# A change to a kernel

A Trainium2 kernel in raw Bass for eight cores. Each change is traced through the code before it is run; then its result is given, and at the end why.

## The inputs

From the reference program:

~~~python
kernel_name = 'mk_seq_postln_d1_jaxref_2048_0b6d9c'
~~~

The reference program's inputs, by name, type and shape, before any split over the cores:

~~~text
L0_attn_x: float32 [4, 2048, 2048]
L0_attn_w_q: float32 [2048, 2048]
L0_attn_w_k: float32 [2048, 2048]
L0_attn_w_v: float32 [2048, 2048]
L0_attn_w_o: float32 [2048, 2048]
L0_attn_gate: float32 [1]
L0_attn_memories: float32 [4, 2048, 2048]
L0_attn_memory_norms: float32 [4, 2048]
L0_ffn_w_up: float32 [4096, 2048]
L0_ffn_w_down: float32 [2048, 4096]
~~~

## The kernel

This version passes the check below. Parts that the changes do not touch are left out, as marked.

~~~python
import math
import numpy as np
import ml_dtypes
from contextlib import ExitStack
import concourse.bass as bass
import concourse.mybir as mybir
from concourse.bass_utils import run_bass_kernel_spmd
F32 = mybir.dt.float32
BF16 = mybir.dt.bfloat16
F8 = mybir.dt.float8e4
ALU = mybir.AluOpType
AX = mybir.AxisListType
AF = mybir.ActivationFunctionType
BF = ml_dtypes.bfloat16
D = 2048
S = 2048
M4 = 4
DI = 4096
NCK = 16
NCI = 32
OWN = 1024
CH = 512
ATT_SCALE = float(128) ** -0.5
# ... lines 24 to 26 left out
Q_EPS = 1e-5
NB8 = 8
QUNITS = ([(oc, 0) for oc in range(4)] + [(oc, 1) for oc in range(4)]
          + [(oc, lc) for oc in range(4, NCK) for lc in (0, 1)]
          + [(oc, lc) for oc in range(NCK) for lc in (2, 3)])
# ... lines 32 to 40 stand in the diff
        return [("m", 0, ss) for ss in FIRST_MEM.get(step, [])]
# ... lines 42 to 56 stand in the diff
    xB = dt("xB", [4 * 128, NCK * CH], F32, kind="ExternalInput")
    x_own = dt("x_own", [OWN, D], F32, kind="ExternalInput")
# ... lines 59 to 64 left out
    wupB = dt("wupB", [8 * 128, NCK * CH], F32, kind="ExternalInput")
    wdnB = dt("wdnB", [4 * 128, NCI * CH], F32, kind="ExternalInput")
# ... lines 67 to 73 left out
    wup8 = dt("wup8", [8 * 128, NCK * CH], F8, kind="Internal")
    wdn8 = dt("wdn8", [4 * 128, NCI * CH], F8, kind="Internal")
    x2d = dt("x2d", [OWN, D], F32, kind="Internal")
    sigd = dt("sigd", [NCK * 128, OWN], BF16, kind="Internal")
    root = ExitStack()
    with root:
        def sem(name):
            return root.enter_context(nc.semaphore(name))
        base = (int(nc.sbuf_base) + 31) // 32 * 32
        def tile(name, parts, cols, dtype, at):
            return nc.alloc_sbuf_tensor_at(name, [parts, cols], dtype, offset=base + at)
        idb = tile("idb", 128, 128, BF16, 212544)
        onerf = tile("onerf", 1, 128, F32, 212000)
        onecf = tile("onecf", 128, 1, F32, 211968)
        gb = tile("gb", 128, 2, F32, 211680)
# ... lines 89 to 91 left out
        swpart = tile("swpart", 128, 128, F32, 210816)
        swr = tile("swr", 1, 8, F32, 210464)
        mntf = tile("mntf", 128, NCK * M4, F32, 210176)
        mntb = tile("mntb", 128, NCK * M4, BF16, 210048)
        xTb = tile("xTb", 128, NCK * S, BF16, 0)
        wq = [tile("wq%d" % i, 128, NCK * 128, BF16, (131072 if i < 8 else 32768) + 4096 * i) for i in range(NCK)]
        qT = tile("qT", 128, NCK * OWN, BF16, 98304)
# ... lines 99 to 101 left out
        sig = [tile("sig%d" % i, 128, CH, BF16, 184320 + 1024 * i) for i in range(3)]
        maskb = tile("maskb", 128, 256, BF16, 187392)
        nmax = tile("nmax", 128, 4, F32, 187904)
        den = tile("den", 128, 4, F32, 187936)
        rden = tile("rden", 128, 4, F32, 187968)
# ... lines 107 to 109 left out
        swst = [tile("swst%d" % i, 128, 1024, F32, 188416 + 4096 * i) for i in range(4)]
        rawT = tile("rawT", 4, OWN, F32, 204800)
        kw = tile("kw", 128, NCK * 256, BF16, 131072)
# ... lines 113 to 129 stand in the diff
        xq = tile("xq", 128, D, BF16, 204800)
        xqT = tile("xqT", 128, 8 * D, BF16, 65536)
        wup = [tile("wup%d" % j, 128, NCK * CH, F8, 131072 + 8192 * j if j < 6 else 98304 + 8192 * (j - 6))
               for j in range(8)]
        wdn = [tile("wdn%d" % u, 128, NCI * CH, F8, at) for u, at in enumerate((65536, 81920, 114688, 98304))]
# ... lines 135 to 137 left out
        rq = [tile("rq0", 128, 1024, BF16, 204800), tile("rq1", 128, 1024, BF16, 206848)]
        rqT = [tile("rqT%d" % ss, 128, DI, BF16, 8192 * ss) for ss in range(8)]
# ... lines 140 to 146 stand in the diff
        pm = tile("pm", 128, 16, F32, 209376)
        c8 = [tile("c8_%d" % i, 128, 8, F32, 209440 + 32 * i) for i in range(17)]
        (ve1, sd1, rs1, nb1, mx1, qs1, f1, rm2, hm2, ih2, s2c, hh2, f2, ve2, sd2, rs2, nb2) = c8
        ps_all = root.enter_context(nc.psum_tensor("ps_all", [128, 4096], F32))
        ps = [ps_all[:, i * 512:(i + 1) * 512] for i in range(8)]
        psb_all = ps_all.bitcast(BF16)
        psb = [psb_all[:, i * 1024:(i + 1) * 1024] for i in range(8)]
        v_own, s_own = sem("v_own"), sem("s_own")
        owned = {"v": 0, "s": 0}
        def vset(ins):
            owned["v"] += 1
            ins.then_inc(v_own, 1)
            nc.vector.wait_ge(v_own, owned["v"])
# ... lines 160 to 166 left out
        wq_in = [sem("wq_in%d" % i) for i in range(NCK)]
        k_in, v_in, sig_in = sem("k_in"), sem("v_in"), sem("sig_in")
        sw_in = [sem("sw_in%d" % i) for i in range(4)]
        mem_in = [sem("mem_in%d" % i) for i in range(4)]
# ... lines 171 to 185 stand in the diff
        wo_in = [sem("wo_in%d" % i) for i in range(4)]
        wu_in = [sem("wu_in%d" % i) for i in range(8)]
        wd_in = [sem("wd_in%d" % i) for i in range(4)]
        x2_in = [sem("x2_in%d" % i) for i in range(4)]
        xr_in, x2_st = [sem("xr_in0"), sem("xr_in1")], [sem("x2_st0"), sem("x2_st1")]
        out_st = [sem("out_st%d" % i) for i in range(4)]
        cell_mm, cell_ev = sem("cell_mm"), sem("cell_ev")
        l1a_v, l1_s, l1b_v, x2_s, l1c_v, mag_s, xq_v = (
            sem(n) for n in ("l1a_v", "l1_s", "l1b_v", "x2_s", "l1c_v", "mag_s", "xq_v"))
        xt_in, rt_in = sem("xt_in"), [sem("rt_in0"), sem("rt_in1")]
        s2_v, sq_s, rq_v = (sem(n) for n in ("s2_v", "sq_s", "rq_v"))
        l2a_v, l2_s, l2b_v, ob_s = (sem(n) for n in ("l2a_v", "l2_s", "l2b_v", "ob_s"))
        WO, UP, DN = 0, 32, 96
# ... lines 199 to 236 stand in the diff
                    g.dma_start(xTb[:, lc * 8192 + dq * 2048: lc * 8192 + (dq + 1) * 2048],
                                xB.ap()[lc * 128:(lc + 1) * 128, dq * 2048:(dq + 1) * 2048]
                                ).then_inc(x_in[lc] if lc else x0_in[dq], 16)
# ... lines 240 to 266 left out
                                ).then_inc(mem_in[mem_slot(k)], 16)
            def sigma(dcs):
# ... lines 269 to 278 stand in the diff
            sigma(range(8, 12))
            g.wait_ge(ac_mm, CELL["o", 55, 0] + 1)
            sigma(range(12, 16))
            g.wait_ge(ac_mm, CELL["v", 7, 15] + 1)
# ... lines 283 to 289 left out
            for ht in range(4):
                g.wait_ge(m_mm, (8 * 12, 8 * 13, 8 * 14, 8 * 14)[ht])
                if ht == 3:
                    g.wait_ge(m_ev, 24)
                for dq in range(4):
# ... lines 295 to 307 stand in the diff
                g.wait_ge(x2_s, b + 1)
                g.dma_start(x2d.ap()[b * 128:(b + 1) * 128, :], yb[b % 2][:]).then_inc(x2_st[b % 2], 16)
            for b in range(6):
# ... lines 311 to 313 left out
                g.dma_start(yb[b % 2][:], x_own.ap()[(b + 2) * 128:(b + 3) * 128, :]).then_inc(xr_in[b % 2], 16)
            keep(6)
            g.wait_ge(cell_mm, UP)
# ... lines 317 to 331 stand in the diff
                if ss >= 4:
                    g.wait_ge(out_st[ss % 4], 16)
                g.dma_start(yd[ss % 4][:], x2d.ap()[ss * 128:(ss + 1) * 128, :]).then_inc(x2_in[ss % 4], 16)
        def sync_program(sy):
            for dst, given in ((idb, identb), (onerf, onesrf), (onecf, onescf), (id4, ident4),
# ... lines 337 to 385 stand in the diff
            for i in range(4):
                sy.wait_ge(out_st[i], 32)
        def tensor_program(t):
            def raw(n):
# ... lines 390 to 397 stand in the diff
                    t.wait_ge(q_ev, n - 3)
                if lc:
                    t.wait_ge(x_in[lc], 64)
                for dc in range(NCK):
                    if n == 0 and dc % 4 == 0:
                        t.wait_ge(x0_in[dc // 4], 16)
                    mm = t.matmul(ps[n % 4][:, 0:CH], wq[oc][:, dc * 128:(dc + 1) * 128],
# ... lines 405 to 417 stand in the diff
                dst = free_cell(("k", p, n))
                for dc in range(NCK):
                    mm = t.matmul(dst[:, 0:CH], kw[:, dc * 256 + hip * 128: dc * 256 + hip * 128 + 128],
# ... lines 421 to 423 left out
            def values(p, kb):
                t.wait_ge(v_in, 16 * (p + 1))
                dst = free_cell(("v", p, kb))
                c0 = (kb // 4) * 8192 + (kb % 4) * 128
                for dc in range(NCK):
                    mm = t.matmul(dst[:, 0:256], xTb[:, c0 + dc * CH: c0 + dc * CH + 128],
                                  vw[:, dc * 256:(dc + 1) * 256], start=(dc == 0), stop=(dc == NCK - 1))
                mm.then_inc(ac_mm, 1)
# ... lines 432 to 438 stand in the diff
                    for oc in range(NCK):
                        mm = t.matmul(ps[0][0:1, 0:M4], sbarF[:, oc:oc + 1], mntf[:, oc * M4:(oc + 1) * M4],
                                      start=(oc == 0), stop=(oc == NCK - 1))
                    mm.then_inc(rel_mm, 1)
# ... lines 443 to 452 left out
            def retrieve(k, ss, dst):
                for dc in range(NCK):
                    mm = t.matmul(dst[:, 0:CH], sigT[:, dc * OWN + ss * 128: dc * OWN + (ss + 1) * 128],
                                  memt[mem_slot(k)][:, dc * CH:(dc + 1) * CH],
                                  start=(dc == 0), stop=(dc == NCK - 1))
                return mm
            def scored(step):
                p, h, j = step // 16, step // 8, step % 8
# ... lines 461 to 507 stand in the diff
                    if kind == "k":
# ... lines 509 to 511 left out
                    else:
# ... lines 513 to 531 stand in the diff
                t.wait_ge(m_ev, 32 * (oc // 4 + 1) - 8)
                if oc >= 2:
                    t.wait_ge(t_ev, oc - 1)
                for ss in range(8):
                    c0 = ss * CH + (oc % 4) * 128
# ... lines 537 to 568 left out
            for ss in range(8):
                for ht in range(4):
# ... lines 571 to 573 left out
                    if ss == 0:
                        t.wait_ge(m_ev, 120)
# ... lines 576 to 581 stand in the diff
                    c = UP + 8 * ss + j
                    dst = cell_bank(c)
# ... lines 584 to 603 left out
        def scalar_program(s):
            s.wait_ge(const_in, 112)
            s.activation(rr[0:1, 15:16], gb[0:1, 0:1], AF.Sigmoid).then_inc(g_sig, 1)
            for n in range(NQ):
                s.wait_ge(q_mm, n + 1)
                if n >= 2:
                    s.wait_ge(q_ev, n - 1)
                s.activation(qneg[n % 2][:], ps[n % 4][:, 0:CH], AF.Relu, scale=-1.0).then_inc(q_relu, 1)
                s.wait_ge(q_relu, n + 1)
                s.activation(qexp[n % 2][:], qneg[n % 2][:], AF.Exp, scale=-1.0).then_inc(q_exp, 1)
# ... lines 614 to 620 stand in the diff
                elif kind == "m":
                    s.wait_ge(ac_mm, i + 1)
                    s.activation(acc[0][:, n * CH:(n + 1) * CH], bank[:, 0:CH], AF.Copy,
                                 scale=coefb[:, n * M4:n * M4 + 1]).then_inc(ac_ev, 1)
                    return
                elif kind == "v":
                    dst, given = vv[p % 2][:, n * 256:(n + 1) * 256], bank[:, 0:256]
                elif kind == "o":
# ... lines 629 to 647 stand in the diff
            for n in range(8):
                taken(("k", 0, n))
# ... lines 650 to 661 stand in the diff
                    taken(cells.pop(0))
# ... lines 663 to 676 stand in the diff
                s.activation(sd1[:, b:b + 1], ve1[:, b:b + 1], AF.Sqrt).then_inc(l1_s, 1)
# ... lines 678 to 697 left out
        def vector_program(v):
# ... lines 699 to 724 stand in the diff
            v.wait_ge(q_ev, NQ)
            vset(v.tensor_reduce(sbarF[:], sbar[:].rearrange("p (c l) -> p c l", l=4), AX.X, ALU.add))
# ... lines 727 to 732 left out
            vset(v.reduce_max(rr[0:1, 4:5], rr[0:1, 0:M4], AX.X))
            v.tensor_single_scalar(rr[0:1, 5:9], rr[0:1, 0:M4], rr[0:1, 4:5], ALU.subtract).then_inc(rel_v, 1)
            v.wait_ge(rel_exp, 1)
# ... lines 736 to 741 stand in the diff
            vset(v.tensor_single_scalar(coefb[:], ps[3][:, 0:8 * M4], ATT_EPS, ALU.max))
            vset(v.reciprocal(coefb[:], coefb[:]))
# ... lines 744 to 750 left out
            def divided(step):
                c = step % 4
# ... lines 753 to 801 stand in the diff
                cols = slice(oc * OWN, (oc + 1) * OWN)
                v.wait_ge(t_mm, oc + 1)
                v.scalar_tensor_tensor(lsT[:, cols], psb[6 + oc % 2][:, 0:1024], gb[:, 0:1], lsT[:, cols],
                                       ALU.mult, ALU.add).then_inc(t_ev, 1)
            v.wait_ge(ac_ev, len(CELL))
            for i in range(120):
# ... lines 808 to 818 left out
                else:
                    if et:
                        v.wait_ge(t_mm, 4 * et)
                    v.scalar_tensor_tensor(mtok[:, ss * CH:(ss + 1) * CH], ps[i % 6][:, 0:CH], coef, sums,
                                           ALU.mult, ALU.add).then_inc(m_ev, 1)
                if k >= 4 and m == 0 and ss >= 2 and ss % 2 == 0:
# ... lines 825 to 833 stand in the diff
                c = WO + 4 * ss + ht
                y = yb[ss % 2][:, ht * CH:(ht + 1) * CH]
                if ht == 0:
# ... lines 837 to 871 left out
            for ss in range(8):
                for ht in range(4):
# ... lines 874 to 879 stand in the diff
                if j == 0 and ss >= 1:
                    v.wait_ge(sq_s, 4 * ss - 4)
                    v.wait_ge(x2_st[0], 64)
# ... lines 883 to 904 left out
            for ss in range(8):
                for j in range(8):
                    up_cell(ss, j)
                    if ss == 0 and j < 4:
# ... lines 909 to 914 stand in the diff
                y = yd[ss % 4][:, u * CH:(u + 1) * CH]
# ... lines 916 to 950 left out
    other = np.full((128, 128), -1e9 if h == 0 else 0.0)
    return np.concatenate([tri, other], axis=1).astype(BF)
# ... lines 953 to 963 left out
def _blocked(w, width):
    rows, cols = w.shape
    b = w.reshape(rows // 128, 128, cols // width, width).transpose(2, 1, 0, 3)
    return np.ascontiguousarray(b.reshape(cols // width * 128, rows // 128 * width))
def kernel(**inputs):
# ... lines 969 to 971 left out
    shared = {
        "wqB": _blocked(f32("L0_attn_w_q").T, 128),
        "wkB": _blocked(f32("L0_attn_w_k").T, 256),
        "wvB": _blocked(f32("L0_attn_w_v").T, 256),
        "woB": _blocked(f32("L0_attn_w_o").T, CH),
        "wupB": _blocked(f32("L0_ffn_w_up").T, CH),
# ... lines 978 to 986 left out
    for core in range(8):
        h = core % 2
# ... lines 989 to 995 stand in the diff
    outp = np.empty((4, S, D), np.float32)
    for core in range(8):
        outp[core // 2, own_rows(core % 2)] = np.asarray(res.results[core]["out"])
    return outp
~~~

## The check

Each version is built for the chip and then run in the instruction-level simulator with its race detector on. The run must end, and the outputs must be finite and agree with the reference within bounds. A version can fail by a data race, a semaphore race, a deadlock, NaN or inf, wrong values, a read of memory that it has not written, or a refusal by the build. The simulator fills memory that was never written with NaN and refuses most reads of bytes that still belong to an earlier tile.

## Change 1, to the kernel above

~~~diff
--- before.py
+++ after.py
@@ -32,9 +32,12 @@
 NQ = len(QUNITS)
 NPAIR = 8
 NSTEP = 16 * NPAIR
-MAG_Q, MAG_KV = 48, 14
-SUM_STEP, THR_STEP, PIECE_STEP, LAST_PAIR = 45, 47, 50, 112
-FIRST_MEM = {123: [0], 124: [1], 125: [2], 126: [3], 127: [4], 128: [5], 129: [6, 7]}
+MAG_Q, MAG_KV = 57, 5
+SUM_STEP, THR_STEP, PIECE_STEP = 5, 7, 10
+S_BANKS = ((0, 1), (1, 1), (2, 2), (4, 2), (0, 3), (3, 3), (0, 4), (2, 4))
+LAG = 4
+LAST_PAIR = 112
+FIRST_MEM = {123: [0], 124: [1], 125: [2], 126: [3], 127: [4], 128: [5], 129: [6], 130: [7]}
 def beside(step):
     p, t = divmod(step, 16)
     if step >= NSTEP or (t >= 8 and p == NPAIR - 1):
@@ -42,15 +45,23 @@
     return [("v", p, t), ("v", p, 8 + t)] if t < 8 else [("k", p + 1, t - 8)]
 def cell_order():
     cells = [("k", 0, n) for n in range(8)]
-    for step in range(NSTEP + 2):
+    for step in range(NSTEP + LAG):
         cells += beside(step)
-        if step % 2 and step >= 3:
-            cells.append(("o", (step - 3) // 2, 0))
+        if step % 2 and step > LAG:
+            cells.append(("o", (step - LAG - 1) // 2, 0))
         if step in (SUM_STEP, THR_STEP):
             cells.append(("w", step, 0))
     return {c: i for i, c in enumerate(cells)}
 CELL = cell_order()
-NA, NP = 30, 64
+NA, NM, NP = 48, 64, 128
+def pieces_a(step):
+    return max(0, min(NA, (step - PIECE_STEP + 1) * NA // 98))
+def pieces_m(i):
+    return NA + max(0, min(NM - NA, (i - 2) // 3))
+def mags_m(i):
+    return 64 + max(0, min(64, (i - 5) * 64 // 104))
+def pieces_u(c):
+    return NM + max(0, min(NP - NM, (c - 1) * 64 // 59))
 def build_program():
     nc = bass.Bass("TRN2", target_bir_lowering=False)
     dt = nc.dram_tensor
@@ -113,17 +124,21 @@
         vw = tile("vw", 128, NCK * 256, BF16, 139264)
         kT = [tile("kT0", 128, 2 * S, BF16, 147456), tile("kT1", 128, 2 * S, BF16, 65536)]
         vv = [tile("vv0", 128, 16 * 256, BF16, 155648), tile("vv1", 128, 16 * 256, BF16, 73728)]
-        pt = [tile("pt0", 128, 16 * 256, BF16, 81920), tile("pt1", 128, 16 * 256, BF16, 90112)]
-        pp = [tile("pp%d" % i, 128, S, BF16, 163840 + 4096 * i) for i in range(3)]
+        pt = [tile("pt%d" % i, 128, 16 * 256, BF16, at) for i, at in enumerate((81920, 90112, 176128))]
+        pp = [tile("pp%d" % i, 128, S, BF16, at) for i, at in enumerate((163840, 167936, 172032, 204800))]
         sigT = tile("sigT", 128, NCK * OWN, BF16, 131072)
         ring = (0, 16384, 32768, 188416)
         memt = [tile("mem%d" % i, 128, NCK * CH, BF16, at) for i, at in enumerate(ring)]
         acc = [tile("acc0", 128, 8 * CH, F32, 49152), tile("acc1", 128, 8 * CH, F32, 81920)]
         mtok = tile("mtok", 128, 8 * CH, BF16, 65536)
-        wstA = [tile("wstA0", 128, 2048, F32, 188416), tile("wstA1", 128, 2048, F32, 196608)]
-        wstM = [tile("wstM0", 128, 2048, F32, 163840), tile("wstM1", 128, 2048, F32, 73728)]
-        tnb = tile("tnb", 128, 2048, BF16, 176128)
-        tout = [tile("tout0", 128, 2048, F8, 180224), tile("tout1", 128, 2048, F8, 182272)]
+        staging = []
+        for at in (188416, 163840, 114688):
+            late = 8192 if at == 163840 else 12288
+            staging.append(([tile("wst0_%d" % at, 128, 1024, F32, at), tile("wst1_%d" % at, 128, 1024, F32, at + 4096)],
+                            tile("tnb_%d" % at, 128, 1024, BF16, at + late),
+                            [tile("tout0_%d" % at, 128, 1024, F8, at + late + 2048),
+                             tile("tout1_%d" % at, 128, 1024, F8, at + late + 3072)]))
+        swdn = [tile("swdn%d" % i, 128, 1024, F32, at) for i, at in enumerate((73728, 77824, 176128, 180224))]
         wos = [tile("wos%d" % i, 128, NCK * CH, BF16, 16384 * i) for i in range(4)]
         yb = [tile("yb0", 128, D, F32, 180224), tile("yb1", 128, D, F32, 188416)]
         mag = tile("mag", 128, D, F32, 196608)
@@ -140,7 +155,7 @@
         yd = [tile("yd%d" % i, 128, D, F32, 131072 + 8192 * i) for i in range(4)]
         magc = tile("magc", 128, 1, F32, 208896)
         sw4 = tile("sw4", 128, 4, F32, 208928)
-        swupb, swdnb, thrup, thrdn = (sw4[:, i:i + 1] for i in range(4))
+        swupb, thrup, swdnb, thrdn = (sw4[:, i:i + 1] for i in range(4))
         st1 = tile("st1", 128, 48, F32, 209056)
         mv1 = tile("mv1", 128, 16, F32, 209248)
         mv2 = tile("mv2", 128, 16, F32, 209312)
@@ -171,15 +186,15 @@
         q_mm, q_cp, q_ev, q_relu, q_exp, raw_mm, raw_v = (
             sem(n) for n in ("q_mm", "q_cp", "q_ev", "q_relu", "q_exp", "raw_mm", "raw_v"))
         sig_st = [sem("sig_st%d" % i) for i in range(3)]
-        s_mm, mx_v, p_s, n_v, tb_mm, pt_ev = (
-            sem(n) for n in ("s_mm", "mx_v", "p_s", "n_v", "tb_mm", "pt_ev"))
+        s_mm, mx_v, p_s, n_v = (sem(n) for n in ("s_mm", "mx_v", "p_s", "n_v"))
+        pt_in = [sem("pt_in%d" % i) for i in range(4)]
         ac_mm, ac_ev = sem("ac_mm"), sem("ac_ev")
         g_sig, g_mm, g_v, sw_red = (sem(n) for n in ("g_sig", "g_mm", "g_v", "sw_red"))
         sg_all = sem("sg_all")
         rel_mm, rel_v, rel_exp, wt_v, wt_mm = (sem(n) for n in ("rel_mm", "rel_v", "rel_exp", "wt_v", "wt_mm"))
         rawt_mm, coef_v = sem("rawt_mm"), sem("coef_v")
         m_mm, m_ev = sem("m_mm"), sem("m_ev")
-        swred_v, swsc_v = sem("swred_v"), sem("swsc_v")
+        swred_v, swsc_v, sw_mm = sem("swred_v"), sem("swsc_v"), sem("sw_mm")
         t_mm, t_ev = sem("t_mm"), sem("t_ev")
         wt_in, wt_st = [sem("wt_in0"), sem("wt_in1")], [sem("wt_st0"), sem("wt_st1")]
         th_v = sem("th_v")
@@ -199,38 +214,29 @@
         def bank_of(c):
             return 2 + c % 6
         def piece(i):
-            if i < 32:
-                j, c = divmod(i, 4)
-                return wup8, wupB, j, c * 2048
-            u, c = divmod(i - 32, 8)
-            return wdn8, wdnB, u, c * 2048
-        def pieces_m(i):
-            return NA + max(0, min(NP - NA, (NP - NA) * (i - 4) // 96))
+            if i < 64:
+                j, c = divmod(i, 8)
+                return wup8, wupB, j, c * 1024
+            u, c = divmod(i - 64, 16)
+            return wdn8, wdnB, u, c * 1024
+        def stage_of(i):
+            return staging[0 if i < NA else 1 if i < NM else 2]
         def mem_slot(k):
             return k % 4 if k else 3
         def mem_full(k):
             return 16 * 4 * len([i for i in range(k + 1) if mem_slot(i) == mem_slot(k)])
-        areas, last_in, before = [], {0: -1, 1: -1}, []
+        last_in, score_pieces = [-1] * 6, []
         for step in range(NSTEP):
-            j = step % 8
-            area = (0, 1) if j >= 4 else (step % 2,)
-            areas.append(area)
-            before.append(max(last_in[a] for a in area))
-            for a in area:
-                last_in[a] = step
+            first, number = S_BANKS[step % 8]
+            banks = range(first, first + number)
+            score_pieces.append(sorted(((b, last_in[b]) for b in banks), key=lambda it: it[1]))
+            for b in banks:
+                last_in[b] = step
         def scores(step):
-            n = 128 * (step % 8 + 1)
-            if len(areas[step]) == 2:
-                return ps_all[:, 0:2048].rearrange("p (w c) -> p w c", w=2)[:, :, 0:n]
-            a = areas[step][0] * 1024
-            return ps_all[:, a:a + 1024].rearrange("p (w c) -> p w c", w=2)[:, :, 0:n]
-        pieces_of, piece_end = [], []
-        for step in range(NSTEP):
-            blocks = 2 * (step % 8 + 1)
-            first = piece_end[-1] if piece_end else 0
-            todo = [(s0, min(s0 + 8, blocks)) for s0 in range(0, blocks, 8)]
-            pieces_of.append([(first + i, s0, s1) for i, (s0, s1) in enumerate(todo)])
-            piece_end.append(first + len(todo))
+            a = S_BANKS[step % 8][0] * CH
+            return ps_all[:, a:a + 256 * (step % 8 + 1)]
+        def own_half(cols):
+            return cols.rearrange("p (b w c) -> p b w c", w=2, c=128)[:, :, 0, :]
         def pool_program(g):
             def chunk(lc):
                 for dq in range(4):
@@ -269,10 +275,11 @@
                 for dc in dcs:
                     g.dma_start(sigT[:, dc * OWN:(dc + 1) * OWN], sigd.ap()[dc * 128:(dc + 1) * 128, :]
                                 ).then_inc(sig_in, 16)
-            g.wait_ge(th_v, NA)
+            g.wait_ge(wt_st[0], 16 * (NA // 2))
+            g.wait_ge(wt_st[1], 16 * (NA // 2))
             memory(0)
             for i in range(3):
-                g.wait_ge(sig_st[i], 16 * len(range(i, 32, 3)))
+                g.wait_ge(sig_st[i], 16 * len(range(i, NQ, 3)))
             g.wait_ge(ac_mm, CELL["k", 7, 7] + 1)
             sigma(range(0, 4))
             g.wait_ge(s_mm, LAST_PAIR)
@@ -295,13 +302,13 @@
                     g.dma_start(wos[ht][:, dq * 2048:(dq + 1) * 2048],
                                 woB.ap()[ht * 128:(ht + 1) * 128, dq * 2048:(dq + 1) * 2048]
                                 ).then_inc(wo_in[ht], 16)
-            g.wait_ge(th_v, NP)
-            g.wait_ge(wt_st[0], 16 * (NP // 2))
-            g.wait_ge(wt_st[1], 16 * (NP // 2))
+            g.wait_ge(sw_red, 128)
             for b in range(2):
                 if b:
                     g.wait_ge(m_mm, 120)
                 g.dma_start(yb[b][:], x_own.ap()[b * 128:(b + 1) * 128, :]).then_inc(xr_in[b], 16)
+            g.wait_ge(wt_st[0], 16 * (NM // 2))
+            g.wait_ge(wt_st[1], 16 * (NM // 2))
             for j in range(6):
                 g.dma_start(wup[j][:], wup8.ap()[j * 128:(j + 1) * 128, :]).then_inc(wu_in[j], 16)
             def keep(b):
@@ -317,15 +324,21 @@
             for j in (6, 7):
                 g.dma_start(wup[j][:], wup8.ap()[j * 128:(j + 1) * 128, :]).then_inc(wu_in[j], 16)
             keep(7)
+            def made(n):
+                g.wait_ge(wt_st[0], 16 * (n // 2))
+                g.wait_ge(wt_st[1], 16 * (n // 2))
             g.wait_ge(cell_mm, UP + 32)
+            made(NM + 16)
             g.dma_start(wdn[0][:], wdn8.ap()[0:128, :]).then_inc(wd_in[0], 16)
+            g.wait_ge(cell_mm, UP + 48)
+            made(NM + 24)
+            g.dma_start(wdn[1][:, 0:8192], wdn8.ap()[128:256, 0:8192]).then_inc(wd_in[1], 16)
+            made(NP)
             g.dma_start(wdn[2][:], wdn8.ap()[256:384, :]).then_inc(wd_in[2], 16)
-            g.wait_ge(cell_mm, UP + 48)
-            g.dma_start(wdn[1][:, 0:8192], wdn8.ap()[128:256, 0:8192]).then_inc(wd_in[1], 16)
+            g.wait_ge(x2_st[0], 64)
+            g.wait_ge(x2_st[1], 64)
             g.wait_ge(cell_mm, DN)
             g.dma_start(wdn[1][:, 8192:16384], wdn8.ap()[128:256, 8192:16384]).then_inc(wd_in[1], 16)
-            g.wait_ge(x2_st[0], 64)
-            g.wait_ge(x2_st[1], 64)
             g.dma_start(yd[0][:], x2d.ap()[0:128, :]).then_inc(x2_in[0], 16)
             g.dma_start(wdn[3][:], wdn8.ap()[384:512, :]).then_inc(wd_in[3], 16)
             for ss in range(1, 8):
@@ -337,49 +350,102 @@
                                (maskb, maskc), (mntf, mnB)):
                 sy.dma_start(dst[:], given.ap()).then_inc(const_in, 16)
             sy.dma_start(gb[0:1, 0:1], gate.ap()).then_inc(const_in, 16)
-            for n in range(32):
-                oc, lc = QUNITS[n]
-                sy.wait_ge(q_ev, n + 1)
-                sy.dma_start(sigd.ap()[oc * 128:(oc + 1) * 128, lc * CH:(lc + 1) * CH], sig[n % 3][:]
-                             ).then_inc(sig_st[n % 3], 16)
-            for i in range(128):
+            def fetch_magnitude(i):
                 buf = i % 4
+                if i < 64:
+                    rb, chb = divmod(i, 8)
+                    part, dst = wupB.ap()[rb * 128:(rb + 1) * 128, chb * 1024:(chb + 1) * 1024], swst[buf]
+                else:
+                    rb, chb = divmod(i - 64, 16)
+                    part, dst = wdnB.ap()[rb * 128:(rb + 1) * 128, chb * 1024:(chb + 1) * 1024], swdn[buf]
                 if i >= 4:
                     sy.wait_ge(sw_red, i - 3)
-                if i < 64:
-                    rb, chb = divmod(i, 8)
-                    part = wupB.ap()[rb * 128:(rb + 1) * 128, chb * 1024:(chb + 1) * 1024]
-                else:
-                    rb, chb = divmod(i - 64, 16)
-                    part = wdnB.ap()[rb * 128:(rb + 1) * 128, chb * 1024:(chb + 1) * 1024]
-                sy.dma_start(swst[buf][:], part).then_inc(sw_in[buf], 16)
-            sy.wait_ge(sw_red, 128)
+                sy.dma_start(dst[:], part).then_inc(sw_in[buf], 16)
+            fetched = 0
+            for n, (oc, lc) in enumerate(QUNITS):
+                sy.wait_ge(q_ev, n + 1)
+                sy.dma_start(sigd.ap()[oc * 128:(oc + 1) * 128, lc * 256:(lc + 1) * 256], own_half(sig[n % 3][:])
+                             ).then_inc(sig_st[n % 3], 16)
+                if n >= 20:
+                    while fetched < min(64, 4 + sum(1 + i % 2 for i in range(NQ - 38, n))):
+                        fetch_magnitude(fetched)
+                        fetched += 1
+            while fetched < 64:
+                fetch_magnitude(fetched)
+                fetched += 1
             def fetch(i):
                 kept, given, row, col = piece(i)
-                wst = wstA if i < NA else wstM
-                sy.dma_start(wst[i % 2][:], given.ap()[row * 128:(row + 1) * 128, col:col + 2048]
+                sy.dma_start(stage_of(i)[0][i % 2][:], given.ap()[row * 128:(row + 1) * 128, col:col + 1024]
                              ).then_inc(wt_in[i % 2], 16)
-            fetch(0)
-            fetch(1)
-            for i in range(NP):
+            def store(i):
                 kept, given, row, col = piece(i)
-                if i + 2 == NA:
-                    sy.wait_ge(n_v, NSTEP)
-                    sy.wait_ge(ac_mm, len(CELL))
                 sy.wait_ge(th_v, i + 1)
-                sy.dma_start(kept.ap()[row * 128:(row + 1) * 128, col:col + 2048], tout[i % 2][:]
+                sy.dma_start(kept.ap()[row * 128:(row + 1) * 128, col:col + 1024], stage_of(i)[2][i % 2][:]
                              ).then_inc(wt_st[i % 2], 16)
-                if i + 2 < NP:
-                    fetch(i + 2)
-            for ss in range(8):
+            def turn(step):
+                i, half = divmod(step, 2)
+                blocks = 2 * (step % 8 + 1)
+                sy.wait_ge(n_v, step + 1)
+                if i >= 3:
+                    sy.wait_ge(ac_mm, CELL["o", i - 3, 0] + 1)
+                dst = pt[i % 3][:, 0:blocks * 256].rearrange("p (c w) -> p c w", w=256)
+                sy.dma_start(dst[:, :, half * 128:(half + 1) * 128], pp[step % 4][:, 0:blocks * 128], transpose=True
+                             ).then_inc(pt_in[step % 4], 16)
+            stored = 0
+            for step in range(NSTEP + 1):
+                if step:
+                    turn(step - 1)
+                if step == THR_STEP:
+                    sy.wait_ge(sw_red, 64)
+                    fetch(0)
+                    fetch(1)
+                while stored < pieces_a(step):
+                    store(stored)
+                    if stored + 2 < NA:
+                        fetch(stored + 2)
+                    stored += 1
+            sy.wait_ge(ac_mm, len(CELL))
+            fetch(NA)
+            fetch(NA + 1)
+            for i in range(4):
+                fetch_magnitude(64 + i)
+            fetched = 68
+            for i in range(120):
+                while stored < pieces_m(i):
+                    store(stored)
+                    if stored + 2 < NM:
+                        fetch(stored + 2)
+                    stored += 1
+                while fetched < min(128, mags_m(i) + 4):
+                    fetch_magnitude(fetched)
+                    fetched += 1
+            def turn_x(ss):
                 sy.wait_ge(xq_v, ss + 1)
                 sy.dma_start(xqT[:, ss * D:(ss + 1) * D].rearrange("p (c w) -> p c w", w=128), xq[:], transpose=True
                              ).then_inc(xt_in, 16)
-            for n in range(32):
+            def turn_r(n):
                 ss, k = divmod(n, 4)
                 sy.wait_ge(rq_v, n + 1)
                 sy.dma_start(rqT[ss][:, k * 1024:(k + 1) * 1024].rearrange("p (c w) -> p c w", w=128), rq[n % 2][:],
                              transpose=True).then_inc(rt_in[n % 2], 16)
+            for ss in range(7):
+                turn_x(ss)
+            sy.wait_ge(cell_mm, UP)
+            fetch(NM)
+            fetch(NM + 1)
+            for c in range(64):
+                ss, j = divmod(c, 8)
+                if ss == 0 and j == 3:
+                    turn_x(7)
+                if ss and 1 <= j <= 4:
+                    turn_r(4 * (ss - 1) + j - 1)
+                while stored < pieces_u(c):
+                    store(stored)
+                    if stored + 2 < NP:
+                        fetch(stored + 2)
+                    stored += 1
+            for k in range(4):
+                turn_r(28 + k)
             for ss in range(8):
                 sy.wait_ge(ob_s, ss + 1)
                 sy.dma_start(out.ap()[ss * 128:(ss + 1) * 128, :], yd[ss % 4][:]).then_inc(out_st[ss % 4], 16)
@@ -390,8 +456,8 @@
                 oc, lc = QUNITS[n]
                 t.wait_ge(mn_in, 16)
                 t.wait_ge(q_ev, n + 1)
-                t.matmul(ps[6 + lc][0:M4, 0:CH], mntb[:, oc * M4:(oc + 1) * M4], sig[n % 3][:],
-                         start=(oc == 0), stop=(oc == NCK - 1)).then_inc(raw_mm, 1)
+                t.matmul(ps[4 + lc % 2][0:M4, (lc // 2) * 256:(lc // 2 + 1) * 256], mntb[:, oc * M4:(oc + 1) * M4],
+                         own_half(sig[n % 3][:]), start=(oc == 0), stop=(oc == NCK - 1)).then_inc(raw_mm, 1)
             for n, (oc, lc) in enumerate(QUNITS):
                 t.wait_ge(wq_in[oc], 16)
                 if n >= 4:
@@ -405,13 +471,13 @@
                                   xTb[:, lc * 8192 + dc * CH: lc * 8192 + (dc + 1) * CH],
                                   start=(dc == 0), stop=(dc == NCK - 1))
                 mm.then_inc(q_mm, 1)
-                if 2 <= n < 34:
+                if n >= 2:
                     raw(n - 2)
             def free_cell(cell):
                 i = CELL[cell]
                 if i >= 2:
                     t.wait_ge(ac_ev, i - 1)
-                return ps[4 + i % 2]
+                return ps[6 + i % 2]
             def keys(p, n):
                 hip, st = divmod(n, 4)
                 t.wait_ge(k_in, 16 * (p + 1))
@@ -432,7 +498,8 @@
             for n in range(8):
                 keys(0, n)
                 if n == 1:
-                    t.wait_ge(q_ev, NQ)
+                    raw(NQ - 2)
+                    raw(NQ - 1)
                     t.wait_ge(g_sig, 1)
                     t.matmul(ps[2][:, 0:1], onerf[:, :], rr[0:1, 15:16], start=True, stop=True).then_inc(g_mm, 1)
                     t.wait_ge(sg_all, 1)
@@ -461,47 +528,35 @@
                 n = 128 * (j + 1)
                 if step % 16 == 0:
                     t.wait_ge(ac_ev, CELL["k", p, 7] + 1)
-                if before[step] >= 0:
-                    t.wait_ge(p_s, before[step] + 1)
-                dst = scores(step)
+                first = S_BANKS[j][0]
                 k0 = (h % 2) * S
                 qq = qT[:, h * OWN + j * 128: h * OWN + (j + 1) * 128]
-                for w in range(2):
-                    for c0 in range(0, n, CH):
-                        c1 = min(n, c0 + CH)
-                        t.matmul(dst[:, w, c0:c1], qq, kT[p % 2][:, k0 + w * OWN + c0: k0 + w * OWN + c1],
-                                 start=True, stop=(c1 < n))
-                for w in range(2):
-                    mm = t.matmul(dst[:, w, n - 128:n], idb[:], maskb[:, w * 128:(w + 1) * 128],
-                                  start=False, stop=True)
+                for b, last in score_pieces[step]:
+                    c0 = (b - first) * CH
+                    c1 = min(c0 + CH, 2 * n)
+                    if last >= 0:
+                        t.wait_ge(p_s, last + 1)
+                    mm = t.matmul(ps[b][:, 0:c1 - c0], qq, kT[p % 2][:, k0 + c0: k0 + c1],
+                                  start=True, stop=(c1 < 2 * n))
+                    if c1 == 2 * n:
+                        mm = t.matmul(ps[b][:, c1 - c0 - 256:c1 - c0], idb[:], maskb[:], start=False, stop=True)
                 mm.then_inc(s_mm, 1)
-            def weights_turned(step):
-                n = 128 * (step % 8 + 1)
-                t.wait_ge(n_v, step + 1)
-                for b, s0, s1 in pieces_of[step]:
-                    if b >= 2:
-                        t.wait_ge(pt_ev, b - 1)
-                    for s_ in range(s0, s1):
-                        c0 = (s_ % 2) * n + (s_ // 2) * 128
-                        mm = t.transpose(psb[6 + b % 2][:, (s_ - s0) * 128:(s_ - s0 + 1) * 128],
-                                         pp[step % 3][:, c0:c0 + 128], idb[:])
-                    mm.then_inc(tb_mm, 1)
             def outputs(i):
                 h, two = divmod(i, 4)
                 p = h // 2
                 step = 2 * i + 1
-                t.wait_ge(pt_ev, piece_end[step])
+                for st in (step - 1, step):
+                    t.wait_ge(pt_in[st % 4], 16 * (st // 4 + 1))
                 t.wait_ge(ac_ev, CELL["v", p, 8 + 2 * two + 1] + 1)
                 dst = free_cell(("o", i, 0))
                 blocks = 4 * two + 4
                 for s_ in range(blocks):
-                    kb = (s_ % 2) * 8 + s_ // 2
                     c0 = 0 if s_ < blocks - 2 else 128
-                    mm = t.matmul(dst[:, c0:256], vv[p % 2][:, kb * 256 + (h % 2) * 128: kb * 256 + (h % 2) * 128 + 128],
+                    mm = t.matmul(dst[:, c0:256], vv[p % 2][:, s_ * 256 + (h % 2) * 128: s_ * 256 + (h % 2) * 128 + 128],
                                   pt[i % 2][:, s_ * 256 + c0:(s_ + 1) * 256],
                                   start=(s_ == 0), stop=(s_ == blocks - 1))
                 mm.then_inc(ac_mm, 1)
-            for step in range(NSTEP + 2):
+            for step in range(NSTEP + LAG):
                 if step < NSTEP:
                     scored(step)
                 for kind, p_, n in beside(step):
@@ -513,19 +568,16 @@
                         t.wait_ge(sig_in, 256)
                         t.wait_ge(mem_in[mem_slot(0)], mem_full(0))
                         retrieve(0, n, free_cell(("m", 0, n))).then_inc(ac_mm, 1)
-                if 1 <= step <= NSTEP:
-                    weights_turned(step - 1)
-                if step % 2 and step >= 3:
-                    outputs((step - 3) // 2)
+                if step % 2 and step > LAG:
+                    outputs((step - LAG - 1) // 2)
                 if step == SUM_STEP:
                     t.wait_ge(swred_v, 1)
                     dst = free_cell(("w", step, 0))
-                    t.matmul(dst[0:1, 0:1], pm[:, 0:1], onecf[:, 0:1], start=True, stop=True)
-                    t.matmul(dst[0:1, 1:2], pm[:, 1:2], onecf[:, 0:1], start=True, stop=True).then_inc(ac_mm, 1)
+                    t.matmul(dst[0:1, 0:1], pm[:, 0:1], onecf[:, 0:1], start=True, stop=True).then_inc(ac_mm, 1)
                 if step == THR_STEP:
                     t.wait_ge(swsc_v, 1)
                     dst = free_cell(("w", step, 0))
-                    t.matmul(dst[:, 0:4], onerf[:, :], swr[0:1, 2:6], start=True, stop=True).then_inc(ac_mm, 1)
+                    t.matmul(dst[:, 0:2], onerf[:, :], swr[0:1, 2:4], start=True, stop=True).then_inc(ac_mm, 1)
             t.wait_ge(p_s, NSTEP)
             t.wait_ge(ac_ev, len(CELL))
             def turned(oc):
@@ -576,6 +628,12 @@
                         t.wait_ge(wo_in[ht], 64)
                     cell_bank(c)
                     projected(ss, ht, range(NCK)).then_inc(cell_mm, 1)
+                    if c == 4:
+                        t.wait_ge(swred_v, 2)
+                        t.matmul(ps[0][0:1, 0:1], pm[:, 1:2], onecf[:, 0:1], start=True, stop=True).then_inc(sw_mm, 1)
+                    if c == 8:
+                        t.wait_ge(swsc_v, 2)
+                        t.matmul(ps[0][:, 0:2], onerf[:, :], swr[0:1, 6:8], start=True, stop=True).then_inc(sw_mm, 1)
             for ss in range(8):
                 t.wait_ge(xt_in, 16 * (ss + 1))
                 for j in range(8):
@@ -614,7 +672,7 @@
             def taken(cell):
                 kind, p, n = cell
                 i = CELL[cell]
-                bank = ps[4 + i % 2]
+                bank = ps[6 + i % 2]
                 if kind == "k":
                     hip, st = divmod(n, 4)
                     dst, given = kT[p % 2][:, hip * S + st * CH: hip * S + (st + 1) * CH], bank[:, 0:CH]
@@ -629,19 +687,9 @@
                     h, two = divmod(p, 4)
                     dst, given = lsT[:, h * OWN + two * 256: h * OWN + (two + 1) * 256], bank[:, 0:256]
                 if kind == "w":
-                    dst, given = (swr[0:1, 0:2], bank[0:1, 0:2]) if p == SUM_STEP else (sw4[:, 0:4], bank[:, 0:4])
+                    dst, given = (swr[0:1, 0:1], bank[0:1, 0:1]) if p == SUM_STEP else (sw4[:, 0:2], bank[:, 0:2])
                 s.wait_ge(ac_mm, i + 1)
                 s.activation(dst, given, AF.Copy).then_inc(ac_ev, 1)
-            def weights_taken(step):
-                i, half = divmod(step, 2)
-                for b, s0, s1 in pieces_of[step]:
-                    s.wait_ge(tb_mm, b + 1)
-                    if i >= 2:
-                        s.wait_ge(ac_mm, CELL["o", i - 2, 0] + 1)
-                    dst = pt[i % 2][:, s0 * 256:s1 * 256].rearrange("p (c w) -> p c w", w=256)
-                    s.activation(dst[:, :, half * 128:(half + 1) * 128],
-                                 psb[6 + b % 2][:, 0:(s1 - s0) * 128].rearrange("p (c w) -> p c w", w=128), AF.Copy
-                                 ).then_inc(pt_ev, 1)
             def rel_weights():
                 s.wait_ge(rel_v, 1)
                 s.activation(rr[0:1, 9:13], rr[0:1, 5:9], AF.Exp).then_inc(rel_exp, 1)
@@ -650,12 +698,10 @@
                 if n == 1:
                     rel_weights()
             s.wait_ge(coef_v, 8)
-            for step in range(NSTEP + 3):
+            for step in range(NSTEP + LAG + 1):
                 cells = beside(step)
-                if 2 <= step <= NSTEP + 1:
-                    weights_taken(step - 2)
-                if step % 2 == 0 and step >= 4:
-                    taken(("o", (step - 4) // 2, 0))
+                if step % 2 == 0 and step > LAG + 1:
+                    taken(("o", (step - LAG - 2) // 2, 0))
                 if step - 1 in (SUM_STEP, THR_STEP):
                     taken(("w", step - 1, 0))
                 if len(cells) == 2 and step < NSTEP:
@@ -663,14 +709,13 @@
                 if step < NSTEP:
                     n = 128 * (step % 8 + 1)
                     s.wait_ge(mx_v, step + 1)
-                    if step >= 3:
-                        s.wait_ge(tb_mm, piece_end[step - 3])
-                    s.activation(pp[step % 3][:, 0:2 * n].rearrange("p (w c) -> p w c", w=2), scores(step), AF.Exp,
+                    if step >= 4:
+                        s.wait_ge(pt_in[step % 4], 16 * (step // 4))
+                    s.activation(pp[step % 4][:, 0:2 * n], scores(step), AF.Exp,
                                  bias=nmax[:, step % 4:step % 4 + 1], accum_out=den[:, step % 4:step % 4 + 1]
                                  ).then_inc(p_s, 1)
                 for cell in cells:
                     taken(cell)
-            s.wait_ge(th_v, NP)
             for b in range(8):
                 y = yb[b % 2][:]
                 s.wait_ge(l1a_v, b + 1)
@@ -699,26 +744,21 @@
             def magnitude(i):
                 buf = i % 4
                 v.wait_ge(sw_in[buf], 16 * (i // 4 + 1))
-                v.reduce_sum(swpart[:, i:i + 1], swst[buf][:], AX.X, apply_absolute_value=True
+                v.reduce_sum(swpart[:, i:i + 1], (swst if i < 64 else swdn)[buf][:], AX.X, apply_absolute_value=True
                              ).then_inc(sw_red, 1)
             mags = 0
             for n, (oc, lc) in enumerate(QUNITS):
-                if lc < 2:
-                    v.wait_ge(q_relu, n + 1)
-                    v.tensor_single_scalar(qT[:, oc * OWN + lc * CH: oc * OWN + (lc + 1) * CH],
-                                           ps[n % 4][:, 0:CH], ATT_SCALE, ALU.mult).then_inc(q_cp, 1)
+                v.wait_ge(q_relu, n + 1)
+                v.tensor_single_scalar(
+                    qT[:, oc * OWN + lc * 256: oc * OWN + (lc + 1) * 256].rearrange("p (b c) -> p b c", c=128),
+                    own_half(ps[n % 4][:, 0:CH]), ATT_SCALE, ALU.mult).then_inc(q_cp, 1)
                 v.wait_ge(q_exp, n + 1)
                 if n >= 3:
                     v.wait_ge(q_ev, n - 2)
-                    v.wait_ge(raw_mm, min(32, n - 2))
-                    v.wait_ge(sig_st[n % 3], 16 * len(range(n % 3, min(n, 32), 3)))
+                    v.wait_ge(raw_mm, n - 2)
+                    v.wait_ge(sig_st[n % 3], 16 * (n // 3))
                 v.scalar_tensor_tensor(sig[n % 3][:], ps[n % 4][:, 0:CH], 0.0, qexp[n % 2][:], ALU.max, ALU.add,
                                        accum_out=sbar[:, oc * 4 + lc: oc * 4 + lc + 1]).then_inc(q_ev, 1)
-                if n == 34:
-                    v.wait_ge(raw_mm, 32)
-                    for lc_ in range(2):
-                        v.tensor_copy(rawT[0:M4, lc_ * CH:(lc_ + 1) * CH], ps[6 + lc_][0:M4, 0:CH]
-                                      ).then_inc(raw_v, 1)
                 for _ in range(1 + n % 2 if n >= NQ - 32 else 0):
                     magnitude(mags)
                     mags += 1
@@ -736,6 +776,10 @@
             vset(v.reduce_sum(rr[0:1, 13:14], rr[0:1, 9:13], AX.X))
             vset(v.reciprocal(rr[0:1, 14:15], rr[0:1, 13:14]))
             v.tensor_single_scalar(rr[0:1, 9:13], rr[0:1, 9:13], rr[0:1, 14:15], ALU.mult).then_inc(wt_v, 1)
+            v.wait_ge(raw_mm, NQ)
+            for half in range(2):
+                v.tensor_copy(rawT[0:M4, :].rearrange("p (k h c) -> p h k c", k=2, h=2)[:, half],
+                              ps[4 + half][0:M4, 0:CH].rearrange("p (k c) -> p k c", k=2)).then_inc(raw_v, 1)
             v.wait_ge(wt_mm, 1)
             vset(v.tensor_copy(wtilb[:], ps[1][:, 0:M4]))
             v.wait_ge(rawt_mm, 1)
@@ -753,49 +797,45 @@
                 n = 128 * (step % 8 + 1)
                 v.wait_ge(p_s, step + 1)
                 vset(v.reciprocal(rden[:, c:c + 1], den[:, c:c + 1]))
-                v.tensor_scalar(pp[step % 3][:, 0:2 * n], pp[step % 3][:, 0:2 * n], rden[:, c:c + 1], gb[:, 1:2],
+                v.tensor_scalar(pp[step % 4][:, 0:2 * n], pp[step % 4][:, 0:2 * n], rden[:, c:c + 1], gb[:, 1:2],
                                 ALU.mult, ALU.mult).then_inc(n_v, 1)
-            def mean_parts():
-                v.wait_ge(sw_red, 128)
-                vset(v.reduce_sum(pm[:, 0:1], swpart[:, 0:64], AX.X))
-                v.reduce_sum(pm[:, 1:2], swpart[:, 64:128], AX.X).then_inc(swred_v, 1)
-            def thresholds():
-                v.wait_ge(ac_ev, CELL["w", SUM_STEP, 0] + 1)
-                vset(v.tensor_scalar(swr[0:1, 2:4], swr[0:1, 0:2], 1.0 / (D * DI), Q_EPS, ALU.mult, ALU.max))
-                v.tensor_single_scalar(swr[0:1, 4:6], swr[0:1, 2:4], 0.5, ALU.mult).then_inc(swsc_v, 1)
-            def ternary_half(n):
-                i, second = divmod(n, 2)
-                thr = thrup if i < 32 else thrdn
-                wst = (wstA if i < NA else wstM)[i % 2]
-                if not second:
-                    v.wait_ge(wt_in[i % 2], 16 * (i // 2 + 1))
-                    if i:
-                        v.wait_ge(th_v, i)
-                    vset(v.tensor_scalar(tnb[:], wst[:], -1.0, thr, ALU.mult, ALU.is_gt))
-                else:
-                    if i >= 2:
-                        v.wait_ge(wt_st[i % 2], 16 * (i // 2))
-                    v.scalar_tensor_tensor(tout[i % 2][:], wst[:], thr, tnb[:],
-                                           ALU.is_gt, ALU.subtract, saturate=False).then_inc(th_v, 1)
-            halves = 0
+            def mean_parts(k):
+                v.wait_ge(sw_red, 64 * (k + 1))
+                v.reduce_sum(pm[:, k:k + 1], swpart[:, 64 * k:64 * (k + 1)], AX.X).then_inc(swred_v, 1)
+            def threshold(total, c):
+                vset(v.tensor_scalar(swr[0:1, c:c + 1], total, 1.0 / (D * DI), Q_EPS, ALU.mult, ALU.max))
+                v.tensor_single_scalar(swr[0:1, c + 1:c + 2], swr[0:1, c:c + 1], 0.5, ALU.mult).then_inc(swsc_v, 1)
+            def ternary(i):
+                thr = thrup if i < 64 else thrdn
+                wst, tnb, tout = stage_of(i)
+                v.wait_ge(wt_in[i % 2], 16 * (i // 2 + 1))
+                if i:
+                    v.wait_ge(th_v, i)
+                vset(v.tensor_scalar(tnb[:], wst[i % 2][:], -1.0, thr, ALU.mult, ALU.is_gt))
+                if i >= 2:
+                    v.wait_ge(wt_st[i % 2], 16 * (i // 2))
+                v.scalar_tensor_tensor(tout[i % 2][:], wst[i % 2][:], thr, tnb[:],
+                                       ALU.is_gt, ALU.subtract, saturate=False).then_inc(th_v, 1)
+            pieces = 0
             for step in range(NSTEP):
                 c = step % 4
                 v.wait_ge(s_mm, step + 1)
-                v.tensor_reduce(nmax[:, c:c + 1], scores(step), AX.XY, ALU.max, negate=True).then_inc(mx_v, 1)
+                v.tensor_reduce(nmax[:, c:c + 1], scores(step), AX.X, ALU.max, negate=True).then_inc(mx_v, 1)
                 if step:
                     divided(step - 1)
-                for _ in range(min(2 if step % 8 < 4 else 1, 128 - mags)):
+                if mags < 64:
                     magnitude(mags)
                     mags += 1
                 if step == SUM_STEP - 1:
-                    mean_parts()
+                    mean_parts(0)
                 if step == SUM_STEP + 1:
-                    thresholds()
+                    v.wait_ge(ac_ev, CELL["w", SUM_STEP, 0] + 1)
+                    threshold(swr[0:1, 0:1], 2)
                 if step == PIECE_STEP - 1:
                     v.wait_ge(ac_ev, CELL["w", THR_STEP, 0] + 1)
-                if step >= PIECE_STEP and halves < 2 * NA:
-                    ternary_half(halves)
-                    halves += 1
+                while pieces < pieces_a(step):
+                    ternary(pieces)
+                    pieces += 1
             divided(NSTEP - 1)
             v.memset(magc[:], MAGIC)
             def gated(oc):
@@ -825,9 +865,13 @@
                     gated(k - 4 + ss // 2 - 1)
                 if k >= 4 and m == 1 and ss == 0:
                     gated(k - 5 + 3)
-                for piece_ in range(pieces_m(i), pieces_m(i + 1)):
-                    ternary_half(2 * piece_)
-                    ternary_half(2 * piece_ + 1)
+                while pieces < pieces_m(i):
+                    ternary(pieces)
+                    pieces += 1
+                while mags < mags_m(i):
+                    magnitude(mags)
+                    mags += 1
+            mean_parts(1)
             for oc in range(12, 16):
                 gated(oc)
             def wo_cell(ss, ht):
@@ -874,6 +918,12 @@
                     wo_cell(ss, ht)
                     if ss:
                         ln1_step(ss - 1, ht)
+                    if ss == 1 and ht == 1:
+                        v.wait_ge(sw_mm, 1)
+                        threshold(ps[0][0:1, 0:1], 6)
+                    if ss == 2 and ht == 1:
+                        v.wait_ge(sw_mm, 2)
+                        vset(v.tensor_copy(sw4[:, 2:4], ps[0][:, 0:2]))
                 ln1_moments(ss)
             def up_cell(ss, j):
                 c = UP + 8 * ss + j
@@ -909,6 +959,9 @@
                         ln1_step(7, j)
                     if ss and 1 <= j <= 4:
                         r_whole(ss - 1, j - 1)
+                    while pieces < pieces_u(8 * ss + j):
+                        ternary(pieces)
+                        pieces += 1
                 r_scale(ss)
             def down_cell(ss, u):
                 c = DN + 4 * ss + u
@@ -989,7 +1042,7 @@
         own, other = own_rows(h), own_rows(1 - h)
         xb = xall[core // 2]
         in_maps.append({
-            **shared, "xB": _blocked(xb[np.concatenate([own, other])].T, CH), "x_own": f32c(xb[own]),
+            **shared, "xB": _blocked(xb[np.stack([own.reshape(8, 128), other.reshape(8, 128)], 1).reshape(-1)].T, CH), "x_own": f32c(xb[own]),
             "gate": gaten, "maskc": _mask(h), **cst,
         })
     res = run_bass_kernel_spmd(nc, in_maps, core_ids=list(range(8)))
~~~

### Trace

1. The diff, hunk by hunk.
 - Constants: MAG_Q 57, MAG_KV 5, SUM/THR/PIECE steps 5/7/10, S_BANKS, LAG 4, NA 48, NM 64, NP 128, and pieces_a/m/u and mags_m.
 - Tiles: pt gets a third buffer (176128), pp a fourth (204800), three `staging` sets, four `swdn`; the `sw4` column names are reordered.
 - Semaphores: pt_in[4] replaces tb_mm/pt_ev; sw_mm is new.
 - Helpers: 1024-column pieces, score banks, `own_half`.
 - Pool: new waits on wt_st, sig_st, sw_red; wdn loads gated by `made`.
 - Sync: sigma stores for all NQ units interleaved with magnitude fetches; transposes of pp by DMA; later fetch/store loops.
 - Tensor: raw into ps[4 + lc % 2], cells in banks 6/7, new scores, two threshold matmuls in ps[0].
 - Scalar: weights_taken removed, pp ring of 4, th_v wait removed.
 - Vector: qT from the own half, rawT copied later, mean/threshold split, ternary pieces over three phases.
 - Host: x rows interleaved own/other by 128.

2. Staging set 0. wst at 188416 and 192512, tnb 200704..202752, tout 202752..204800, all inside the four `swst` buffers (188416..204800). Could a fetch overwrite a magnitude still being read? `sy.wait_ge(sw_red, 64)` comes before `fetch(0)`; tnb and tout are written only by VectorE, after a wt_in wait that follows those fetches. Closed. `memory(0)` lands at 188416 and waits for both wt_st at 16*24, all 48 stores.

3. Staging set 1 covers 163840..176128, the old pp0..pp2. `sy.wait_ge(ac_mm, len(CELL))` precedes `fetch(NA)`, and the last `outputs` waits on pt_in, so the pp reads have landed. swdn2/3 lie on pt2, whose last reader is also an "o" cell counted by ac_mm. The pool loads wup[0..5] (131072..180224) after sw_red 128 and wt_st for NM.

4. Staging set 2 (114688..131072) is fetched after `sy.wait_ge(cell_mm, UP)`; wdn[2] takes those bytes after `made(NP)`. pieces_m(119) = 64 and pieces_u(63) = 128, so the loops reach their totals: (119-2)//3 = 39 is clamped to 16, and 62*64//59 = 67 is clamped to 64.

5. Threshold columns: `threshold(swr[0:1, 0:1], 2)` fills swr 2 and 3, broadcast to sw4 0:2 = swupb, thrup. swr 6:8 goes to sw4 2:4 = swdnb, thrdn. The new unpacking order matches.

6. Raw groups. lc 0 and 2 share bank 4 in columns 0:256 and 256:512. Does the second group's `start` clear a live sum? QUNITS finishes every lc 0/1 unit before any lc 2/3 unit, so the bits cleared belong to a finished group, whose data stays.

7. The Q phase, SyncE side. NQ is 4+4+24+32 = 64. For each n, sync waits q_ev n+1, stores sig[n % 3], then, for n >= 20, runs `while fetched < min(64, 4 + sum(1 + i % 2 for i in range(NQ - 38, n)))`. NQ - 38 = 26.
 - n = 20..26: the sum is empty, the target is 4, and fetches 0..3 issue without a sw_red wait.
 - n = 27: the sum is 1 + 26 % 2 = 1, the target is 5. `fetch_magnitude(4)` runs `sy.wait_ge(sw_red, i - 3)`, that is sw_red >= 1. Store 27 has been issued; store 28 comes after this wait in sync's own stream.

8. Who raises sw_red to 1? Only `magnitude(i)` on VectorE, with `.then_inc(sw_red, 1)`. In the Q loop it is called from `for _ in range(1 + n % 2 if n >= NQ - 32 else 0):`, a context line that the hunk leaves as it was. NQ - 32 = 32, so magnitude(0) runs only at the end of unit n = 32. From n = 32 the count is 16*1 + 16*2 = 48, the old MAG_Q; the new 57 equals 19*1 + 19*2 for a start at 26. The sync loop follows the new start, the vector loop the old one.

9. Is this only a delay? VectorE must get from n = 27 to n = 32 without further sigma stores. Its wait is `v.wait_ge(sig_st[n % 3], 16 * (n // 3))`.
 - n = 28: sig_st[1] >= 144, nine stores: 1, 4, ..., 25. Issued.
 - n = 29: sig_st[2] >= 144: 2, ..., 26. Issued.
 - n = 30: sig_st[0] >= 160: 0, 3, ..., 27, ten stores. Store 27 was issued before the blocking wait. Met.
 - n = 31: sig_st[1] >= 160: 1, 4, ..., 28, ten stores. Store 28 sits behind sync's sw_red >= 1 wait.
 So VectorE stops at n = 31 with magnitude(0) still one unit ahead.

10. Could something else break the cycle? sig_st is incremented only by the printed sync stores. sw_red is incremented in `magnitude` alone among the printed lines, and its calls outside the Q loop come after that loop in VectorE's program order. Lines left out after the Q loop may use MAG_Q, but VectorE cannot reach them. The original sync loop issued all its sigma stores before any magnitude fetch, so this coupling is new. TensorE then waits on q_ev, and ScalarE on q_mm/q_ev; neither touches the two semaphores. The cycle is closed: sync waits for sw_red 1, VectorE for sig_st[1] 160.

11. Remaining places, briefly. pp3 lies on rawT (204800..208896); ScalarE waits coef_v 8 before the step loop, after rawT is consumed. pt[i % 3] is reused after `ac_mm` of CELL["o", i - 3, 0]. With FIRST_MEM up to 130, LAG 4 gives steps to 131, and the last "o" cell (63) falls at step 131. Nothing here comes before the Q phase stall.

12. Weighing. The stall follows from counts alone and holds on every schedule, at unit 31 of the first phase, before scores, pieces or thresholds are touched. The steps that closed show no earlier race or wrong read. The forecast is a hang: SyncE waits for ever for the first magnitude sum, and VectorE for the sigma store queued behind that wait.

Verdict before the run: it deadlocks (chance of passing: 3 in 100).

### Result

The version deadlocked.

~~~text
DeadlockException: Deadlock detected!
simulate(): machine quiescent with 5 timeline(s) still parked — deadlock:
  Core 0: DVE waits for SP, SP waits for DVE.
  Core 0: DVE is stuck at I-14969 (EventSemaphore, just before kernel.py:760): sig_st1 (Sem147) is 144 and must be >= 160. SP I-534 (DMACopy, kernel.py:367) would add 16, but comes 3 instructions after I-531, where SP is stuck; 11 more instructions would add to it.
  Core 0: SP is stuck at I-531 (EventSemaphore, just before kernel.py:363): sw_red (Sem162) is 0 and must be >= 1. DVE I-14979 (TensorReduce, kernel.py:747) would add 1, but comes 10 instructions after I-14969, where DVE is stuck; 127 more instructions would add to it.
  Core 0: PE is stuck at I-2442 (EventSemaphore, just before kernel.py:459): q_ev (Sem141) is 31 and must be >= 32. DVE I-14970 (TensorScalarPtr, kernel.py:760) would add 1, but comes 1 instruction after I-14969, where DVE is stuck; 32 more instructions would add to it.
  Core 0: PL is stuck at I-231 (EventSemaphore, just before kernel.py:263): q_mm (Sem139) is 34 and must be >= 36. PE I-2462 (Matmult, kernel.py:470) would add 1, but comes 20 instructions after I-2442, where PE is stuck; 29 more instructions would add to it.
  Core 0: ACT is stuck at I-13528 (EventSemaphore, just before kernel.py:669): q_ev (Sem141) is 31 and must be >= 32. DVE I-14970 (TensorScalarPtr, kernel.py:760) would add 1, but comes 1 instruction after I-14969, where DVE is stuck; 32 more instructions would add to it.
~~~

## Trying a fix

Steps 7 to 10 found it: SP's `sw_red` is 0, needs 1; DVE's `sig_st1` is 144, needs 160. The change's SyncE sum starts at `NQ - 38`, DVE's context line at `NQ - 32`. DVE must start at 26, as `MAG_Q` 57 requires. The other printed magnitude schedules already agree.

~~~diff
--- before.py
+++ after.py
@@ -760,5 +760,5 @@
                 v.scalar_tensor_tensor(sig[n % 3][:], ps[n % 4][:, 0:CH], 0.0, qexp[n % 2][:], ALU.max, ALU.add,
                                        accum_out=sbar[:, oc * 4 + lc: oc * 4 + lc + 1]).then_inc(q_ev, 1)
-                for _ in range(1 + n % 2 if n >= NQ - 32 else 0):
+                for _ in range(1 + n % 2 if n >= NQ - 38 else 0):
                     magnitude(mags)
                     mags += 1
~~~

At unit n SyncE now asks only for sums VectorE made through unit n - 1, and store n is already issued. VectorE uses at most three sums over two units against four prefetched buffers, so both directions are covered. The Q phase gives 57 sums, 62 with `MAG_KV` if the left-out lines use it so, and steps 0 and 1 finish 64. The risk is a hidden fault in the later phases, which were rewritten widely. Chance of passing: 77 in 100.

The patched version failed with a data race.

~~~text
RaceCondition: Single-core race (core 0)
READ(pt0_98) without proper synchronization with prior op WRITE(pt0_98) that updates pt_in2 to 32, but this READ only waited on pt_in2 >= 16. The prior op is SDMA packets on HWDGE queue of SP (qSPDynamicHW) engines 0,1,2,3,4,5,6,7,8,9,10,11,12,13,14,15 (#141 on engine 0).
Prior Instruction I-737 :  SP DmaTransposeAnt out=[dt.bfloat16@pt0_98_set:[[4096, 128], [256, 14], [1, 128]]] in=[dt.bfloat16@pp2_103_set:[[2048, 128], [1, 1792]]] tile_src_rows=16 tile_src_cols=128  update:S[pt_in2]+=16
Current Instruction I-3687 :  PE Matmult out=[dt.float32@ps_all_set+3072:[[4096, 128], [1, 256]]] in=[dt.bfloat16@pt0_98_set:[[4096, 128], [1, 256]], dt.bfloat16@vv0_96_set:[[4096, 128], [1, 128]]] start_tensor_calc=True stop_tensor_calc=False tile_size=(128, 128) tile_position=(0, 0) 
~~~

### A second try, on top of the first

The first deadlock is gone and a fault it hid now shows. I-737 turns 14 blocks from `pp2` into `pt0` and raises `pt_in2` to 32: that is step 6, output pair 3, since `turn` writes `pt[i % 3]`. I-3687 is the first matmul of an output, and it still reads by the context line `pt[i % 2]`. Output 2 therefore reads `pt0` instead of `pt2`. It waits on `pt_in0` and `pt_in1` for steps 4 and 5; its `pt_in2` count of 16 comes from output 1. `turn(6)` waits only for output 0, so it races with that read, which would also take the wrong weights. The change enlarged the ring to three but left the reader at two. A stronger wait would keep the wrong tile, so the reader must index by three. The printed `pp` accesses already use four.

~~~diff
--- before.py
+++ after.py
@@ -554,5 +554,5 @@
                     c0 = 0 if s_ < blocks - 2 else 128
                     mm = t.matmul(dst[:, c0:256], vv[p % 2][:, s_ * 256 + (h % 2) * 128: s_ * 256 + (h % 2) * 128 + 128],
-                                  pt[i % 2][:, s_ * 256 + c0:(s_ + 1) * 256],
+                                  pt[i % 3][:, s_ * 256 + c0:(s_ + 1) * 256],
                                   start=(s_ == 0), stop=(s_ == blocks - 1))
                 mm.then_inc(ac_mm, 1)
~~~

Writer and reader now use one tile per output, and the waits on both `pt_in` counts cover its two steps. Reuse for output i waits for output i - 3, the tile's last reader. Values for the first two outputs of a head are covered by `free_cell`, whose wait reaches `v` 5 and `v` 7 when blocks 3 and 7 are needed. No tile or count is added. Another stale line in the memory or feed-forward phases remains the risk. Chance of passing: 80 in 100.

The patched version passed the check.

The run confirms both edits together: every wait was met, no race was reported and the outputs agreed with the reference; the patched version was not run on a chip. Each edit cures its fault and gives up nothing of the change. The first try's 62 sums rest on a guess at left-out lines, as its forecast says. The wait on `CELL["v", p, 8 + 2 * two + 1]` still follows the old block order and could be mended: only `free_cell` covers `v` 7.

## Why change 1 failed

The rule for the deadlock comes from the code: each engine's program meets its waits in order, and neither increment can come first. Before the change the same vector line was harmless, because SyncE issued every sigma store before any magnitude fetch. A chip would hang too. The Trainium skill's DMA page puts the wait on the issuing sequencer before dispatch, and its page on hangs lists unsatisfiable semaphore waits as a cause.

The second fault has another rule: writer and reader of a ring must index it by the same length, because the count that a reader waits for vouches for the tile written under that count and not for a later write. Before the change the printed writer, `weights_taken`, used `pt[i % 2]` as `outputs` does, and it waited for output i - 2. On a chip the order of that read and the transpose would be left open, and with either order output 2 would read a tile that holds another output's weights.

The trace in hindsight. The forecast of a deadlock was right, by the real cause. Steps 7 to 9 decided it, and the first run bears out their numbers.

Step 3 is false in "swdn2/3 lie on pt2, whose last reader is also an "o" cell": `outputs` reads `pt[i % 2]`, so no printed matmul reads pt2 at all. Step 11 repeats the oversight: it checks the reuse of `pt[i % 3]` as `turn` writes it and never compares the reader's index, which first differs at i = 2 (2 % 3 = 2, 2 % 2 = 0). Step 12 then says that the closed steps show no earlier race or wrong read. The fault comes later than the stall, so the forecast was safe from it, but it was real: once the deadlock was cured, the next run reported the race on pt0.

Step 10 mentions left-out lines but does not rest on them. The first result settles its cycle. The patched version passed with both indices mended, so no third fault lay behind them for this check.

To carry over. When a change makes a producer's prefetch run interleaved with stores that the consumer waits for, compare the loop's start on both engines, and check that each wait newly placed ahead of a store can be met without that store. When it lengthens a ring, compare the index at each writer and each reader, context lines included.
